# A change to a kernel

A Trainium2 kernel in raw Bass. Each change is traced through the code before it is run; then its result is given, and at the end why.

## The inputs

From the reference program:

~~~python
kernel_name = 'mk_conv_seq_d2_conv_nhwc768_r4_cd877f'
~~~

The reference program's inputs, by name, type and shape:

~~~text
x: float32 [8, 16, 16, 192]
L0_conv_qkv_w: float32 [192, 576]
L0_conv_qkv_b: float32 [576]
L0_conv_proj_w: float32 [192, 192]
L0_conv_proj_b: float32 [192]
L0_conv_rel_pos_h: float32 [27, 16]
L0_conv_rel_pos_w: float32 [27, 16]
L0_conv_norm1_w: float32 [192]
L0_conv_norm1_b: float32 [192]
L0_conv_norm2_w: float32 [192]
L0_conv_norm2_b: float32 [192]
L0_conv_fc1_w: float32 [192, 768]
L0_conv_fc1_b: float32 [768]
L0_conv_fc2_w: float32 [768, 192]
L0_conv_fc2_b: float32 [192]
L1_conv_wq: float32 [192, 576]
L1_conv_bq: float32 [576]
L1_conv_wk: float32 [192, 576]
L1_conv_bk: float32 [576]
L1_conv_wv: float32 [192, 576]
L1_conv_bv: float32 [576]
L1_conv_rel_pos_0: float32 [31, 48]
L1_conv_rel_pos_1: float32 [31, 48]
L1_conv_wo: float32 [576, 192]
L1_conv_bo: float32 [192]
L1_conv_ln1_scale: float32 [192]
L1_conv_ln1_offset: float32 [192]
L1_conv_ln2_scale: float32 [192]
L1_conv_ln2_offset: float32 [192]
L1_conv_w1: float32 [192, 768]
L1_conv_b1: float32 [768]
L1_conv_w2: float32 [768, 192]
L1_conv_b2: float32 [192]
~~~

## The kernel

This version passes the check below. Parts that the changes do not touch are left out, as marked.

~~~python
from contextlib import ExitStack
import numpy as np
import concourse.bass as bass
from concourse import mybir
F32 = mybir.dt.float32
F32R = mybir.dt.float32r
ALU = mybir.AluOpType
ACT = mybir.ActivationFunctionType
AX = mybir.AxisListType
P = 128
B, H, W, C = 8, 16, 16, 192
T = H * W
NT = T // P
CH = C // 2
MLP = 4 * C
NM = MLP // P
EPS = 1e-5
HEADS = 12
WS = 14
D0 = C // HEADS
D1 = 48
GH0 = CH // D0
NPAIR = HEADS // 2
N0 = WS * WS
HT0 = N0 // 2
# ... lines 26 to 31 stand in the diff
K1ROWS = K1REL + 2 * H
NEG = -1.0e30
L0_UNITS = [("main", 4 * q + j) if s == 0 else ("rem", 2 * q + j)
            for q in range(3) for s, j in ((0, 0), (0, 1), (1, 0), (0, 2), (0, 3), (1, 1))]
class Img:
    def __init__(self, pair, par):
        self.pair, self.par = pair, par
    def at(self, per, k):
        return self.pair * (2 * per) + (self.par * per + k)
    def counts(self, per, k):
        value = self.at(per, k)
        return not isinstance(value, int) or value > 0
# ... lines 44 to 46 left out
    def parity(self):
        return self.par % 2
    def next(self):
        return Img(self.pair, self.par + 1)
    def prev(self):
        return Img(self.pair, self.par - 1)
# ... lines 53 to 70 left out
def build(nc, a, out):
    with ExitStack() as ctx:
        def sb(name, shape, dt=F32):
            return ctx.enter_context(nc.sbuf_tensor(name, shape, dt))
# ... lines 75 to 79 left out
        def sem(name):
            return ctx.enter_context(nc.semaphore(name))
        bank = [ctx.enter_context(nc.psum_tensor(f"bank{i}", [P, 512], F32)) for i in range(8)]
        S_BANK, PT_BANK, O_BANK, G_BANK = bank[0:3], bank[3:5], bank[5], bank[6:8]
        Y_BANK = O_BANK
        x_all = sb("x_all", [P, B * NT, C])
# ... lines 86 to 93 stand in the diff
        late_shapes = {"fc1_0": (CH, 2, MLP), "fc1_1": (CH, 2, MLP),
# ... lines 95 to 101 stand in the diff
            letters = "abc"[:len(shape)]
            return view.rearrange(f"p ({' '.join(letters)}) -> p {' '.join(letters)}", **dict(zip(letters, shape)))
        wqkv0 = sb("wqkv0", [CH, 2, 3 * C])
# ... lines 105 to 109 left out
        wv1, wv1_low = whole_and_low("wv1", [CH, 2, HEADS * D1])
        wo1 = sb("wo1", [P, NPAIR, C])
        lnw = [sb(f"lnw{i}", [CH, 2]) for i in range(4)]
# ... lines 113 to 119 stand in the diff
        vb0 = sb("vb0", [P, 3])
        vb1 = sb("vb1", [P, NPAIR])
        obias = [sb(f"obias{l}", [P, C]) for l in range(2)]
# ... lines 123 to 141 left out
        xhat = sb("xhat", [P, NT, C])
        xnT, xnL = whole_and_low("xnT", [CH, 2, T])
# ... lines 144 to 157 stand in the diff
        VR0 = [carve(NREM, f"VR0_{i}", HEADS, 32) for i in range(2)]
        area = sb("area", [P, 2 * NT * HEADS * 64 + (8 + NPAIR) * T])
        PTm0 = area[0:HT0, 0:HEADS * 2 * N0].rearrange("p (h k q) -> p h k q", h=HEADS, k=2)
# ... lines 161 to 175 left out
        ld_norm = sem("ld_norm")
        ld_first = sem("ld_first")
# ... lines 178 to 184 stand in the diff
        zeroed_v = sem("zeroed_v")
        zeroed_even = sem("zeroed_even")
        zeroed_odd = sem("zeroed_odd")
# ... lines 188 to 194 left out
        kpad_done = sem("kpad_done")
# ... lines 196 to 200 left out
        def col(v, n, off=0, p=CH):
            return v[off:off + p * n].rearrange("(c p) -> p c", p=p)
# ... lines 203 to 206 left out
        def table_loads(i, name):
            r_, rep, d = relnat[i].shape
            return [(relnat[i], a[name].unsqueeze(1).broadcast_to([r_, rep, d]))]
        qkvb = a["L0_conv_qkv_b"]
        for_norm = [(ident[:], a["c_ident"])] + norm_loads(0, "L0_conv_norm1_w", "L0_conv_norm1_b")
# ... lines 212 to 219 stand in the diff
        later = [(fc1w[0][:], a["L0_conv_fc1_w"].rearrange("(c p) n -> p c n", p=CH)),
                 (fc2w[0][:], a["L0_conv_fc2_w"].rearrange("(m p) n -> p m n", p=P)),
# ... lines 222 to 233 left out
        for j in range(4):
            late.append((wproj0[32 * j:32 * j + D0, :, :],
                         a["L0_conv_proj_w"].rearrange("(q j d) n -> j d q n", j=4, d=D0)[j]))
            late.append((vb0[32 * j:32 * j + D0, :], qkvb[2 * C:].rearrange("(q j d) -> j d q", j=4, d=D0)[j]))
        for j in range(2):
# ... lines 239 to 251 stand in the diff
            eng.sem_inc(landed[name], 1)
        class Norm:
# ... lines 254 to 276 left out
            def dve_xhat(self, eng, n, transposed, per, k):
# ... lines 278 to 280 left out
                for t in range(NT):
                    nc.vector.tensor_scalar(xhat[:, t, :], self.x(n, t), lnag[:, t, 0:1], lnrs[:, t:t + 1],
                                            ALU.subtract, ALU.mult).then_inc(self.xhat, 1)
        class Mlp:
            def __init__(self, l, func, x_sem, done, last):
# ... lines 286 to 297 left out
            def act_weights(self, eng):
                whole, high, _ = fc1s[self.l]
                for half in (slice(0, MLP // 2), slice(MLP // 2, MLP)):
                    nc.scalar.copy(high[:, :, half], whole[:, :, half]).then_inc(self.whi, 1)
# ... lines 302 to 324 left out
            def dve_norm(self, eng, n):
# ... lines 326 to 328 left out
                for dst in (xnT, xnH):
                    nc.vector.tensor_scalar(dst[:, 1, :], G_BANK[1][0:CH, 0:T], lnw[2 * self.l + 1][:, 1:2],
                                            lnb[2 * self.l + 1][:, 1:2], ALU.mult, ALU.add).then_inc(self.xn[1], 1)
# ... lines 332 to 396 left out
            def run(self, eng, which, between=None, following=None):
# ... lines 398 to 458 left out
        class Attention:
            def __init__(self, l, x_before, done, units, pv_after):
# ... lines 461 to 470 left out
                self.s_rdy = sem(s + "scores")
                self.m_rdy = sem(s + "max")
                self.e_rdy = sem(s + "exp")
# ... lines 474 to 477 left out
                self.pv = sem(s + "values")
                self.ao = [sem(s + "aoA"), sem(s + "aoB")]
                self.y = sem(s + "proj")
# ... lines 481 to 488 stand in the diff
                    eng.wait_ge(self.e_rdy, n.at(self.NTL, used))
                self.emit_scores(eng, n, u).then_inc(self.s_rdy, 1)
            def score_tiles(self, u):
                rows, cols, k = self.tiles(u)[0][0], self.tiles(u)[0][1], len(self.tiles(u))
                return S_BANK[u % 3][0:rows, 0:k * cols].rearrange("p (t c) -> p t c", t=k)
            def dve_max(self, eng, n, u):
                eng.wait_ge(self.s_rdy, n.at(self.NU, u + 1))
# ... lines 496 to 498 left out
            def act_exp(self, eng, n, u):
                eng.wait_ge(self.m_rdy, n.at(self.NU, u + 1))
                if n.counts(self.NU, u - 2):
                    eng.wait_ge(self.t_rdy, n.at(self.NU, u - 2))
                sc = self.score_tiles(u)
                rows, k, cols = sc.shape
                for t in range(k):
                    nc.scalar.activation(Pb[u % 3][0:rows, t, 0:cols], sc[:, t, :], ACT.Exp,
                                         bias=nmax[0:rows, u % 3, t:t + 1],
                                         accum_out=esum[0:rows, u % 3, t:t + 1]).then_inc(self.e_rdy, 1)
            def dve_norm(self, eng, n, u):
                rows, _, keep = self.tiles(u)[0]
                k = len(self.tiles(u))
                eng.wait_ge(self.e_rdy, n.at(self.NTL, self.cum[u + 1]))
                nc.vector.reciprocal(rsum[0:rows, u % 3, 0:k], esum[0:rows, u % 3, 0:k]).then_inc(self.r_rdy, 1)
                eng.wait_ge(self.r_rdy, n.at(self.NU, u + 1))
                for t in range(k):
                    nc.vector.tensor_scalar(Pb[u % 3][0:rows, t, 0:keep], Pb[u % 3][0:rows, t, 0:keep],
                                            rsum[0:rows, u % 3, t:t + 1], None, ALU.mult).then_inc(self.p_rdy, 1)
            def pe_probsT(self, eng, n, u):
                eng.wait_ge(self.p_rdy, n.at(self.NTL, self.cum[u + 1]))
                m, v = (n, u - 2) if u >= 2 else (n.prev(), self.NU + u - 2)
                e = self.pt_engine(v)
                if m.counts(self.pt_cum[e][-1], self.pt_cum[e][v + 1]):
                    eng.wait_ge(self.pt[e], m.at(self.pt_cum[e][-1], self.pt_cum[e][v + 1]))
                if len(self.tiles(u)) == 1:
                    land(eng, "pe")
                self.emit_probsT(eng, n, u).then_inc(self.t_rdy, 1)
            def pt_out(self, eng, n, u, copy):
                eng.wait_ge(self.t_rdy, n.at(self.NU, u + 1))
# ... lines 529 to 531 left out
                copy(*self.pt_views(u)).then_inc(self.pt[self.pt_engine(u)], 1)
# ... lines 533 to 535 left out
            def pe_transpose_x(self, eng, n):
                for c in range(2):
                    self.g_free(eng, n, c, 0)
                    for t in range(NT):
                        eng.wait_ge(self.norm.xhat, n.at(NT, t + 1))
                        mm = nc.tensor.transpose(G_BANK[c][0:CH, t * P:(t + 1) * P],
                                                 xhat[:, t, c * CH:(c + 1) * CH], ident[:])
                    mm.then_inc(self.g_rdy[c], 1)
# ... lines 544 to 550 left out
            def dve_xn(self, eng, n):
# ... lines 552 to 555 left out
                nc.vector.tensor_scalar(xnT[:, 1, :], G_BANK[1][0:CH, 0:T], lnw[2 * self.l][:, 1:2],
                                        lnb[2 * self.l][:, 1:2], ALU.mult, ALU.add).then_inc(self.g_out[1], 1)
# ... lines 558 to 564 left out
            def pool_xbias(self, eng, n):
                s, v = self.norm.x_before(n)
                eng.wait_ge(s, v)
                if n.counts(1, 0):
                    eng.wait_ge(self.done, n.at(1, 0))
# ... lines 570 to 580 left out
            def run(self, eng, which, meanwhile=None, between={}, started=False, before_v=None, following=None):
# ... lines 582 to 604 left out
                def step(n, has_prev, has_next):
                    def ahead(u, k):
                        if u + k < self.NU:
                            return n, u + k
                        return (n.next(), u + k - self.NU) if has_next else None
# ... lines 610 to 630 left out
            def groups_at(self, n, u, has_prev):
                behind = u - self.VALUES_BEHIND
                if behind < 0:
                    return [(n.prev(), g) for g in self.pv_after.get(self.NU + behind, ())] if has_prev else []
                return [(n, g) for g in self.pv_after.get(behind, ())]
            def pe_slot(self, eng, n, u, has_prev, ahead):
                if ahead(u, 3):
                    self.pe_scores(eng, *ahead(u, 3))
                self.pe_probsT(eng, n, u)
                if u == 2 and ahead(self.NU - 1, 1):
                    self.pe_transpose_x(eng, n.next())
                for m, g in self.groups_at(n, u, has_prev):
                    self.pe_values(eng, m, g)
                if u == self.VALUES_BEHIND and has_prev:
                    self.pe_back(eng, n.prev())
# ... lines 646 to 685 left out
        class Attention0(Attention):
# ... lines 687 to 689 left out
            VALUES_BEHIND = 1
            def pt_engine(self, u):
                return int(self.units[u][0] == "rem" or u % 6 == 3)
# ... lines 693 to 716 stand in the diff
                if kind == "main":
                    for kc in range(2):
# ... lines 719 to 723 left out
            def pt_views(self, u):
                kind, h = self.units[u]
# ... lines 726 to 731 left out
            def pe_values(self, eng, n, q):
                p = n.parity
                for e in range(2):
                    eng.wait_ge(self.pt[e], n.at(self.pt_cum[e][-1], self.pt_cum[e][6 * q + 6]))
                if q == 0 and n.counts(1, 0):
                    eng.wait_ge(self.done, n.at(1, 0))
                if n.counts(9, 3 * q):
                    eng.wait_ge(self.ao[0], n.at(9, 3 * q))
                if n.counts(3, q):
                    eng.wait_ge(self.ao[1], n.at(3, q))
                for kc in range(2):
                    for j in range(4):
                        nc.tensor.matmul(O_BANK[32 * j:32 * j + 32, 0:N0], V0[p][:, kc, 4 * q + j, :],
                                         PTm0[:, 4 * q + j, kc, :], start=(kc == 0), stop=(kc == 1))
                for j in range(4):
                    mm = nc.tensor.matmul(O_BANK[32 * j:32 * j + 32, N0:T], VR0[p][:, 4 * q + j, :],
                                          PTr0[:, 2 * q + j // 2, RPAD * (j % 2):RPAD * (j % 2) + NREM],
                                          start=True, stop=True)
                mm.then_inc(self.pv, 1)
# ... lines 751 to 763 left out
            def dve_ao(self, eng, n, q):
# ... lines 765 to 768 left out
                nc.vector.tensor_copy(self.ao_view(q)[:, 0:WS, 0:WS],
                                      O_BANK[:, 0:N0].rearrange("p (r c) -> p r c", c=WS)).then_inc(self.ao[1], 1)
            def pe_back(self, eng, n):
                eng.wait_ge(self.ao[0], n.at(9, 9))
                eng.wait_ge(self.ao[1], n.at(3, 3))
                if n.counts(1, 0):
                    eng.wait_ge(self.done, n.at(1, 0))
                for t in range(NT):
                    for q in range(3):
                        mm = nc.tensor.matmul(Y_BANK[:, t * C:(t + 1) * C], AO0[:, q, t * P:(t + 1) * P],
                                              wproj0[:, q, :], start=(q == 0), stop=(q == 2))
                mm.then_inc(self.y, 1)
# ... lines 781 to 791 left out
            def dve_xn(self, eng, n):
# ... lines 793 to 796 left out
                nc.vector.tensor_scalar(*self.xn_views(1), lnw[0][:, 1:2], lnb[0][:, 1:2],
                                        ALU.mult, ALU.add).then_inc(self.xmain[1], 1)
# ... lines 799 to 805 left out
                                              xnT[:, c, :], start=(c == 0), stop=(c == 1))
                    mm.then_inc(self.g_rdy[b], 1)
# ... lines 808 to 815 stand in the diff
                                     bias=qb0[:, g:g + 1]).then_inc(self.g_out[0], 1)
# ... lines 817 to 824 stand in the diff
                for t in range(2):
                    self.g_free(eng, n, t, 4)
# ... lines 827 to 853 left out
            def pe_rel(self, eng, n, b):
                eng.wait_ge(self.g_out[0], n.at(6, 3))
                if isinstance(n.pair, int) and n.pair == 0:
                    eng.wait_ge(relw_h0_done, WS)
                    eng.wait_ge(relw_w0_done, WS)
# ... lines 859 to 861 left out
                for i in range(WS):
                    mm = nc.tensor.matmul(lines[:, i:H:WS, :], relw[1 - b][:, i, :, :].rearrange("k h w -> k (h w)"),
                                          qv[:, i:H:WS, :, :], start=True, stop=True)
# ... lines 865 to 887 stand in the diff
                    eng.wait_ge(self.g_out[0], n.at(6, 3))
                    land(eng, "sp")
                    eng.wait_ge(self.g_out[1], n.at(5, 3))
                    land(eng, "sp")
                    if n.counts(self.NU, -self.NU):
                        eng.wait_ge(self.s_rdy, n.at(self.NU, -self.NU))
                    land(eng, "sp")
                    if n.counts(6, -6):
# ... lines 896 to 903 stand in the diff
                    land(eng, "sp")
                    self.scatter_rel(eng, p, range(GH0 // 2) if n.index0() else range(GH0))
# ... lines 906 to 911 left out
            def pool_front(self, eng, n):
# ... lines 913 to 919 left out
                def gather(dst, src, semaphore):
                    v = src.rearrange("p h (r c) -> p h r c", c=W)
                    for lo, hi, r, c in cuts:
# ... lines 923 to 939 stand in the diff
                self.pe_fronts = {2: [self.pe_transpose_x], 3: each(self.pe_qk, (0,)), 4: each(self.pe_qk, (1,)),
                                  6: each(self.pe_rel, (1,)), 7: each(self.pe_rel, (0,)), 10: [self.pe_v]}
# ... lines 942 to 945 left out
        class Attention1(Attention):
# ... lines 947 to 949 left out
            VALUES_BEHIND = 1
# ... lines 951 to 954 left out
            def emit_scores(self, eng, n, u):
                p = n.parity
                if u == 0:
                    eng.wait_ge(self.scat, n.at(64, 64))
                    eng.wait_ge(self.relscat, n.at(64, 64))
# ... lines 960 to 974 left out
            def pe_values(self, eng, n, q):
                p = n.parity
                for e in range(2):
                    eng.wait_ge(self.pt[e], n.at(self.pt_cum[e][-1], self.pt_cum[e][2 * q + 2]))
                if q == 0 and n.counts(1, 0):
                    eng.wait_ge(self.done, n.at(1, 0))
                if n.counts(NPAIR, q):
                    eng.wait_ge(self.ao[0], n.at(NPAIR, q))
                for kc in range(2):
                    for j in range(2):
                        mm = nc.tensor.matmul(O_BANK[64 * j:64 * j + 64, 0:T], V1[p][:, kc, 2 * q + j, :],
                                              PT1[:, (2 * q + j) % 4, kc, :], start=(kc == 0), stop=(kc == 1))
                mm.then_inc(self.pv, 1)
            def act_ao(self, eng, n, q):
                eng.wait_ge(self.pv, n.at(NPAIR, q + 1))
                if n.counts(1, 0):
                    eng.wait_ge(self.y, n.at(1, 0))
                nc.scalar.copy(AO1[:, q, :], O_BANK[:, 0:T]).then_inc(self.ao[0], 1)
            def dve_ao(self, eng, n, q):
                pass
            def pe_back(self, eng, n):
                eng.wait_ge(self.ao[0], n.at(NPAIR, NPAIR))
                if n.counts(1, 0):
                    eng.wait_ge(self.done, n.at(1, 0))
                for t in range(NT):
                    for q in range(NPAIR):
                        mm = nc.tensor.matmul(Y_BANK[:, t * C:(t + 1) * C], AO1[:, q, t * P:(t + 1) * P],
                                              wo1[:, q, :], start=(q == 0), stop=(q == NPAIR - 1))
                mm.then_inc(self.y, 1)
            def act_xn(self, eng, n):
# ... lines 1005 to 1008 left out
                for dst, done in ((xnT, self.x_whole[0]), (xnH, self.g_out[0])):
                    nc.scalar.activation(dst[:, 0, :], G_BANK[0][0:CH, 0:T], ACT.Identity,
                                         scale=lnw[2][:, 0:1], bias=lnb[2][:, 0:1]).then_inc(done, 1)
            def dve_xn(self, eng, n):
# ... lines 1013 to 1016 left out
                for dst, done in ((xnT, self.x_whole[1]), (xnH, self.g_out[1])):
                    nc.vector.tensor_scalar(dst[:, 1, :], G_BANK[1][0:CH, 0:T], lnw[2][:, 1:2], lnb[2][:, 1:2],
                                            ALU.mult, ALU.add).then_inc(done, 1)
# ... lines 1020 to 1048 left out
            def pe_v(self, eng, n, t):
                half = HEADS * D1 // 2
# ... lines 1051 to 1084 left out
            def rel_views(self, b, s):
                rows = slice(64 * s, 64 * s + 64)
                src = G_BANK[b][rows, 0:8 * 48]
                dst = self.reld[rows, :, :].rearrange("p g (r c) -> p g r c", c=W)
# ... lines 1089 to 1091 left out
            def act_rel(self, eng, n):
                eng.wait_ge(self.g_rdy[0], n.at(10, 8))
                if n.counts(64, 0):
                    eng.wait_ge(self.relscat, n.at(64, 0))
                    eng.wait_ge(self.relscat_w, n.at(64, 0))
                for s in range(2):
                    nc.scalar.copy(*self.rel_views(0, s)).then_inc(self.g_out[0], 1)
            def dve_rel(self, eng, n):
                eng.wait_ge(self.g_rdy[1], n.at(10, 8))
                if n.counts(64, 0):
                    eng.wait_ge(self.relscat, n.at(64, 0))
# ... lines 1103 to 1105 left out
            def sp(self, eng):
                def image(n):
                    p = n.parity
                    if n.counts(self.NU, -self.NU):
                        eng.wait_ge(self.s_rdy, n.at(self.NU, -self.NU))
# ... lines 1111 to 1113 left out
                    for j in range(2):
                        eng.dma_start(Q1[p][0:D1, j:HEADS:2, :], self.qd[D1 * j:D1 * (j + 1), :, :]).then_inc(self.scat, 16)
                    eng.wait_ge(self.g_out[1], n.at(11, 7))
                    land(eng, "sp")
                    for j in range(2):
                        eng.dma_start(K1[p][0:D1, j:HEADS:2, :], self.kd[D1 * j:D1 * (j + 1), :, :]).then_inc(self.scat, 16)
# ... lines 1120 to 1128 left out
            def scatter_rel(self, eng, n, halves):
                for s in halves:
                    for j in range(2):
                        at = K1REL + H * (s // 2)
                        first = 6 * (s % 2) + j
                        eng.dma_start(Q1[n.parity][at:at + H, first:first + 5:2, :],
                                      self.reld[32 * s + H * j:32 * s + H * (j + 1), :, :])\
                           .then_inc((self.relscat, self.relscat_w)[s // 2], 16)
            def pool_front(self, eng, n):
                if n.counts(self.NU, -self.NU):
                    eng.wait_ge(self.s_rdy, n.at(self.NU, -self.NU))
# ... lines 1140 to 1143 left out
            def start(self, eng, which, mlp, part):
# ... lines 1145 to 1153 left out
                    self.norm.dve_xhat(eng, n, self.g_rdy[1], 10, -9)
                else:
# ... lines 1156 to 1162 stand in the diff
                self.pe_fronts = {2: [self.pe_transpose_x], 3: each(self.pe_qk, (0, 1, 2)), 4: each(self.pe_qk, (3, 4)),
                                  5: each(self.pe_qk, (5,)) + [self.pe_rel], 7: each(self.pe_v, (0,)),
# ... lines 1165 to 1171 left out
        a0 = Attention0(0, lambda n: (ld_x0 if n.index0() else ld_x, 16), xdone[0], L0_UNITS, {6 * q + 5: [q] for q in range(3)})
# ... lines 1173 to 1180 left out
            if i:
                eng.wait_ge(xdone[i - 1], B)
# ... lines 1183 to 1189 stand in the diff
        tab_bank = O_BANK
        relw_spec = ((WS, GH0, blk0), (WS, GH0, blk0), (H, 2, blk1), (W, 2, blk1))
        def spread(engine, i):
            win, heads, blk = relw_spec[i]
# ... lines 1194 to 1202 left out
        def pe_meanwhile(pe):
# ... lines 1204 to 1207 left out
            for l, (w, k) in enumerate(((wproj0, 3), (wo1, NPAIR))):
                for q in range(k):
                    mm = nc.tensor.matmul(O_BANK[:, l * C:(l + 1) * C], vbc[l][:, q, :], w[:, q, :],
# ... lines 1211 to 1219 stand in the diff
                nc.vector.tensor_copy(reltab[i][:], tab_bank[0:CH, 32 * i:32 * i + 31]).then_inc(prep_dve, 1)
# ... lines 1221 to 1228 stand in the diff
                nc.vector.tensor_tensor(obias[l][:], O_BANK[:, l * C:(l + 1) * C], obias[l][:], ALU.add)\
                  .then_inc(obias_done, 1)
# ... lines 1231 to 1233 left out
        def act_weights1(act, n):
            if weights_at(n) is not None:
                whole, high, _ = attention1_weights[weights_at(n)]
                nc.scalar.copy(high, whole).then_inc(w1_high, 1)
# ... lines 1238 to 1248 left out
        def _(sp):
            sp.dma_start(x_all[:, 0:NT, :], x_view[:, 0:NT, :]).then_inc(ld_x0, 16)
            for dst, src in for_norm:
                sp.dma_start(dst, src).then_inc(ld_norm, 16)
            for dst, src in first:
# ... lines 1254 to 1269 stand in the diff
                sp.dma_start(dst, src).then_inc(ld_rows1, 16)
            a1.sp(sp)
            for n in range(B):
                sp.wait_ge(xdone[3], n + 1)
                sp.dma_start(out_view[:, bass.ds(n * NT, NT), :], x_all[:, bass.ds(n * NT, NT), :]).then_inc(out_done, 16)
            sp.wait_ge(out_done, 16 * B)
# ... lines 1276 to 1297 stand in the diff
                pool.wait_ge(ld_const, 16 * len(first_rows))
            a0.run_pool(pool, following=lambda e: m0.norm.pool_rstd(e, Img(0, 0)), before_front=tables)
# ... lines 1300 to 1310 left out
        def _(pe):
            pe.wait_ge(ld_norm, 16 * len(for_norm))
            def tables(pe):
                pe.wait_ge(ld_first, 16 * len(first))
# ... lines 1315 to 1319 left out
            pe.wait_ge(relw_done, H + W)
# ... lines 1321 to 1325 left out
            a1.run(pe, "pe", started=True, before_v=v_space, following=lambda e, part: m1.start(e, "pe", a1, part))
            stage_start(pe, 3)
# ... lines 1328 to 1335 stand in the diff
            def scatter_first(act):
                act.wait_ge(a0.g_out[0], 4)
                act.wait_ge(a0.g_out[1], 4)
                a0.scatter_rel(act, 0, range(GH0 // 2, GH0))
                act.wait_ge(zeroed_v, 4)
# ... lines 1341 to 1346 left out
            a1.run(act, "act", m1.act_weights, started=True, following=lambda e, part: m1.start(e, "act", a1, part))
            stage_start(act, 3)
# ... lines 1349 to 1355 stand in the diff
                dve.wait_ge(prep_pe, 2)
                for i in (0, 1):
                    nc.vector.tensor_copy(reltab[i][:], tab_bank[0:CH, 32 * i:32 * i + 27]).then_inc(prep_dve, 1)
# ... lines 1359 to 1370 stand in the diff
            a1.run(dve, "dve", started=True, following=lambda e, part: m1.start(e, "dve", a1, part))
            stage_start(dve, 3)
# ... lines 1373 to 1406 left out
~~~

## The check

Each version is built for the chip and then run in the instruction-level simulator with its race detector on. The run must end, and the outputs must be finite and agree with the reference within bounds. A version can fail by a data race, a semaphore race, a deadlock, NaN or inf, wrong values, a read of memory that it has not written, or a refusal by the build. The simulator fills memory that was never written with NaN and refuses most reads of bytes that still belong to an earlier tile. The race detector takes semaphore waits and drains, with what follows from them, as order. Queue order serves between TensorE's matmuls and transposes, except in the row-tile case below; on another engine it does not order a compute instruction's write after an earlier compute instruction's read, whatever the distance. It also counts as data races, when nothing orders them, two engines on one PSUM bank and 32-partition quadrant, reads included; two matmuls from different row tiles of one tiling mode into one bank and quadrant; and two Pool instructions in which different Q7 cores both read or both write the same 16 partitions, the cores being counted from each operand's start partition. A wait on an engine's compute instruction covers its earlier compute instructions. Most reads of SBUF or PSUM bytes last written under another tensor's name are refused, padding included.

## Change 1, to the kernel above

~~~diff
--- before.py
+++ after.py
@@ -26,6 +26,7 @@
 NREM = T - N0
 EDGE = H - WS
 RPAD = 64
+HALF = P // 2
 K0ROWS = D0 + 2 * WS
 KR0ROWS = K0ROWS + 3
 K1REL = D1
@@ -86,8 +87,8 @@
         x_view = a["x"].rearrange("b (t r) w c -> (r w) (b t) c", t=NT)
         out_view = out.rearrange("b (t r) w c -> (r w) (b t) c", t=NT)
         ident = sb("ident", [P, P])
-        early_sizes = {"KP0": HEADS * N0, "QR0_0": HEADS * RPAD, "QR0_1": HEADS * RPAD, "KR0_0": HEADS * NREM,
-                       "KR0_1": HEADS * NREM, "V0_0": 2 * HEADS * 32, "V0_1": 2 * HEADS * 32,
+        early_sizes = {"KP0": NPAIR * N0, "QR0_0": NPAIR * RPAD, "QR0_1": NPAIR * RPAD, "KR0_0": NPAIR * NREM,
+                       "KR0_1": NPAIR * NREM, "V0_0": 2 * HEADS * 32, "V0_1": 2 * HEADS * 32,
                        "VR0_0": HEADS * 32, "VR0_1": HEADS * 32,
                        "relw_h0": WS * GH0 * WS, "relw_w0": WS * GH0 * WS}
         early = lent("early", [P, sum(early_sizes.values())])
@@ -95,7 +96,7 @@
                        "wq1": (CH, 2, HEADS * D1), "wk1": (CH, 2, HEADS * D1), "wv1": (CH, 2, HEADS * D1)}
         high = {name: sb(f"{name}_high", list(shape), F32R) for name, shape in late_shapes.items()}
         relw1 = [sb("relw_h1", [CH, H, 2, H]), sb("relw_w1", [CH, W, 2, W])]
-        sb("early_rest", [P, sum(early_sizes.values()) - sum(s_[1] * s_[2] for s_ in late_shapes.values()) - 2 * H * 2 * H])
+        assert sum(early_sizes.values()) <= sum(s_[1] * s_[2] for s_ in late_shapes.values()) + 2 * H * 2 * H
         def carve(rows, name, *shape):
             at = sum(list(early_sizes.values())[:list(early_sizes).index(name)])
             view = early[0:rows, at:at + early_sizes[name]]
@@ -113,7 +114,7 @@
         lnb = [sb(f"lnb{i}", [CH, 2]) for i in range(4)]
         qb0 = sb("qb0", [CH, 2])
         kb0 = sb("kb0", [CH, 2])
-        kpad0 = sb("kpad0", [D0, HEADS])
+        kpad0 = sb("kpad0", [HALF + D0, NPAIR])
         qb1 = sb("qb1", [CH, NPAIR])
         kb1 = sb("kb1", [CH, NPAIR])
         fc1b = [sb(f"fc1b{l}", [P, NM]) for l in range(2)]
@@ -144,14 +145,17 @@
         xnH = sb("xnH", [CH, 2, T], F32R)
         xns = (xnT[:], xnH[:], xnL[:])
         xbias = sb("xbias", [P, NT, C])
-        Q1 = [sb(f"Q_{i}", [K1ROWS, HEADS, T]) for i in range(2)]
-        K1 = [sb(f"K_{i}", [K1ROWS, HEADS, T]) for i in range(2)]
-        Q0, K0 = Q1, K1
-        dense = [sb("dense_q", [CH, NPAIR, T]), sb("dense_k", [CH, NPAIR, T])]
+        QK = [sb(f"QK_{i}", [P, 2 * HEADS, T]) for i in range(2)]
+        Q1 = [qk[0:K1ROWS, 0:HEADS, :] for qk in QK]
+        K1 = [qk[0:K1ROWS, HEADS:2 * HEADS, :] for qk in QK]
+        Q0 = [qk[:, 0:NPAIR, :] for qk in QK]
+        K0 = [qk[:, NPAIR:HEADS, :] for qk in QK]
+        dense = sb("dense", [CH, 2 * NPAIR, T])
         rel_dense = sb("rel_dense", [P, 3, T])
-        QR0 = [carve(K1ROWS, f"QR0_{i}", HEADS, RPAD) for i in range(2)]
-        KR0 = [carve(K1ROWS, f"KR0_{i}", HEADS, NREM) for i in range(2)]
-        KP0 = carve(K1ROWS, "KP0", HEADS, N0)
+        QR0 = [carve(P, f"QR0_{i}", NPAIR, RPAD) for i in range(2)]
+        KR0 = [carve(P, f"KR0_{i}", NPAIR, NREM) for i in range(2)]
+        KP0 = carve(P, "KP0", NPAIR, N0)
+        k_const, q_const = sb("k_const", [HALF, T]), sb("q_const", [HALF, T])
         xr0 = sb("xr0", [CH, 2, NREM])
         xm0 = rel_dense[0:CH].rearrange("p g t -> p (g t)")[:, 0:2 * N0].rearrange("p (c t) -> p c t", c=2)
         V0 = [carve(HT0, f"V0_{i}", 2, HEADS, 32) for i in range(2)]
@@ -178,7 +182,8 @@
         ld_w = sem("ld_w")
         ld_later = sem("ld_later")
         ld_zeroed = sem("ld_zeroed")
-        ld_odd = sem("ld_odd")
+        ld_rows0 = sem("ld_rows0")
+        zeroed_const = sem("zeroed_const")
         ld_const = sem("ld_const")
         zeroed = sem("zeroed")
         zeroed_pad = sem("zeroed_pad")
@@ -212,8 +217,9 @@
         first = [(wqkv0[:], a["L0_conv_qkv_w"].rearrange("(c p) n -> p c n", p=CH)),
                  (flip27[:], a["c_flip27"]), (blk0[:], a["c_blk0"])]
         first += table_loads(0, "L0_conv_rel_pos_h") + table_loads(1, "L0_conv_rel_pos_w")
-        first += [(qb0[:], col(qkvb, 2)), (kb0[:], col(qkvb, 2, C)),
-                  (kpad0[:], qkvb[C:2 * C].rearrange("(h d) -> d h", d=D0))]
+        first += [(qb0[:], col(qkvb, 2)), (kb0[:], col(qkvb, 2, C))]
+        first += [(kpad0[HALF * j:HALF * j + D0, :], qkvb[C:2 * C].rearrange("(i j d) -> j d i", j=2, d=D0)[j])
+                  for j in range(2)]
         rest = [(flip[:], a["c_flip31"]), (blk1[:], a["c_blk1"])]
         rest += table_loads(2, "L1_conv_rel_pos_0") + table_loads(3, "L1_conv_rel_pos_1")
         rest += [(obias[0][:], bcast(a["L0_conv_proj_b"])), (obias[1][:], bcast(a["L1_conv_bo"]))]
@@ -239,13 +245,16 @@
             late.append((wo1[64 * j:64 * j + D1, :, :],
                          a["L1_conv_wo"].rearrange("(q j d) n -> j d q n", j=2, d=D1)[j]))
             late.append((vb1[64 * j:64 * j + D1, :], a["L1_conv_bv"].rearrange("(q j d) -> j d q", j=2, d=D1)[j]))
-        def per_head(v):
-            return v.unsqueeze(1).broadcast_to([v.shape[0], HEADS, v.shape[1]])
-        def constant_rows(i):
-            return [(KR0[i][D0:KR0ROWS], per_head(a["c_hotrem"])), (QR0[i][K0ROWS:KR0ROWS], per_head(a["c_qwin"])),
-                    (K1[i][D0:K0ROWS], per_head(a["c_hot0"]))]
-        first_rows = [(KP0[D0:KR0ROWS], per_head(a["c_hotpad"]))] + constant_rows(0)
-        late_odd = constant_rows(1)
+        def per_head(v, heads=HEADS):
+            return v.unsqueeze(1).broadcast_to([v.shape[0], heads, v.shape[1]])
+        def at_remainder(tile, table, first):
+            e, v = EDGE * WS, tile[K0ROWS:KR0ROWS, :].rearrange("p (r c) -> p r c", c=W)
+            for lo, hi, r, c in ((0, e, slice(0, WS), slice(WS, W)), (e, 2 * e, slice(WS, H), slice(0, WS)),
+                                 (2 * e, NREM, slice(WS, H), slice(WS, W))):
+                yield (v[:, r, c], table[first:first + 3, lo:hi].rearrange("p (r c) -> p r c", c=c.stop - c.start))
+        first_rows = [(KP0[at + D0:at + KR0ROWS], per_head(a["c_hotpad"], NPAIR)) for at in (0, HALF)]
+        operand_rows = [(k_const[D0:K0ROWS, :], a["c_hot0"]), *at_remainder(k_const, a["c_hotrem"], 2 * WS),
+                        *at_remainder(q_const, a["c_qwin"], 0)]
         rows1 = [(K1[i][K1REL:K1ROWS], per_head(a["c_hot1"])) for i in range(2)]
         landed = {e: sem(f"landed_{e}") for e in ("pe", "dve", "pool", "sp")}
         def land(eng, name):
@@ -481,8 +490,6 @@
                 self.xb = sem(s + "xbias")
                 self.g_rdy = [sem(s + "g0"), sem(s + "g1")]
                 self.g_out = [sem(s + "g0out"), sem(s + "g1out")]
-                self.scat = sem(s + "scatter")
-                self.relscat = sem(s + "relscat")
             def pe_scores(self, eng, n, u):
                 used = self.cum[u - 2] if u >= 2 else self.cum[self.NU + u - 2] - self.NTL
                 if n.counts(self.NTL, used):
@@ -693,24 +700,48 @@
             def tiles(self, u):
                 return [(P, N0, N0)] * 2 if self.units[u][0] == "main" else [(P, NREM + N0, NREM)]
             def emit_scores(self, eng, n, u):
-                kind, h = self.units[u]
+                h = self.units[u][1]
                 p = n.parity
-                if u == 0:
-                    eng.wait_ge(self.scat, n.at(16 * 2 * GH0, 16 * 2 * GH0))
-                    eng.wait_ge(self.relscat, n.at(16 * 2 * GH0, 16 * 2 * GH0))
-                if kind == "main":
-                    k = K0[p][:, h, :].rearrange("k (r c) -> k r c", c=W)[:, 0:WS, 0:WS]
-                    for t in range(2):
-                        mm = nc.tensor.matmul(S_BANK[u % 3][:, t * N0:(t + 1) * N0],
-                                              Q0[p][:, h, t * P:(t + 1) * P], k, start=True, stop=True)
-                    return mm
                 eng.wait_ge(self.gath, n.at(6, 6))
                 land(eng, "pe")
-                for j in range(2):
-                    for keys, lo, hi in ((KR0[p], 0, NREM), (KP0, NREM, NREM + N0)):
-                        mm = nc.tensor.matmul(S_BANK[u % 3][RPAD * j:RPAD * (j + 1), lo:hi],
-                                              QR0[p][0:KR0ROWS, 2 * h + j, :], keys[0:KR0ROWS, 2 * h + j, :], start=True, stop=True)
+                for keys, lo, hi in ((KR0[p], 0, NREM), (KP0, NREM, NREM + N0)):
+                    for j in range(2):
+                        rows = slice(HALF * j, HALF * (j + 1))
+                        mm = nc.tensor.matmul(S_BANK[u % 3][rows, lo:hi], QR0[p][rows, h, :], keys[rows, h, :],
+                                              start=True, stop=True)
                 return mm
+            def pe_scores(self, eng, n, u):
+                if u % 3 == 2:
+                    super().pe_scores(eng, n, u)
+                if u % 3:
+                    return
+                p, i = n.parity, u // 3
+                used = self.cum[u - 1] if u else -self.NTL + self.cum[self.NU - 1]
+                if n.counts(self.NTL, used):
+                    eng.wait_ge(self.e_rdy, n.at(self.NTL, used))
+                if i < 3:
+                    eng.wait_ge(self.scat[i], n.at(16 * 2, 16 * 2))
+                    eng.wait_ge(self.relscat[i], n.at(16 * 4, 16 * 4))
+                for t in range(2):
+                    for j in range(2):
+                        rows = slice(HALF * j, HALF * (j + 1))
+                        k = K0[p][rows, i, :].rearrange("k (r c) -> k r c", c=W)[:, 0:WS, 0:WS]
+                        mm = nc.tensor.matmul(S_BANK[(u + j) % 3][:, t * N0:(t + 1) * N0],
+                                              Q0[p][rows, i, t * P:(t + 1) * P], k, start=True, stop=True)
+                        if t == 1:
+                            mm.then_inc(self.s_rdy, 1)
+            def pe_slot(self, eng, n, u, has_prev, ahead):
+                if u % 3 == 2 and ahead(u, 3):
+                    self.pe_scores(eng, *ahead(u, 3))
+                self.pe_probsT(eng, n, u)
+                if u % 3 == 0 and ahead(u, 3):
+                    self.pe_scores(eng, *ahead(u, 3))
+                if u == 2 and ahead(self.NU - 1, 1):
+                    self.pe_transpose_x(eng, n.next())
+                for m, g in self.groups_at(n, u, has_prev):
+                    self.pe_values(eng, m, g)
+                if u == self.VALUES_BEHIND and has_prev:
+                    self.pe_back(eng, n.prev())
             def emit_probsT(self, eng, n, u):
                 kind, h = self.units[u]
                 pb, ptb = Pb[u % 3], PT_BANK[u % 2]
@@ -808,8 +839,9 @@
             def act_q(self, eng, n, g):
                 eng.wait_ge(self.g_rdy[0], n.at(6, 2 + g))
                 if g == 0:
-                    if n.counts(16 * 2 * GH0, 0):
-                        eng.wait_ge(self.scat, n.at(16 * 2 * GH0, 0))
+                    if n.counts(1, 0):
+                        for i in range(3):
+                            eng.wait_ge(self.scat[i], n.at(16 * 2, 0))
                     if n.counts(6, 0):
                         eng.wait_ge(self.g_rdy[0], n.at(6, 0))
                 nc.scalar.activation(self.qd[:, g, :], G_BANK[0][0:CH, 0:T], ACT.Identity,
@@ -817,8 +849,9 @@
             def dve_k(self, eng, n, g):
                 eng.wait_ge(self.g_rdy[1], n.at(5, 2 + g))
                 if g == 0:
-                    if n.counts(16 * 2 * GH0, 0):
-                        eng.wait_ge(self.scat, n.at(16 * 2 * GH0, 0))
+                    if n.counts(1, 0):
+                        for i in range(3):
+                            eng.wait_ge(self.scat[i], n.at(16 * 2, 0))
                 nc.vector.tensor_scalar(self.kd[:, g, :], G_BANK[1][0:CH, 0:T], kb0[:, g:g + 1], D0 ** -0.5,
                                         ALU.add, ALU.mult).then_inc(self.g_out[1], 1)
             def pe_v(self, eng, n):
@@ -865,23 +898,26 @@
                 mm.then_inc(self.g_rdy[b], 1)
             def dve_rel(self, eng, n):
                 eng.wait_ge(self.g_rdy[1], n.at(5, 4))
-                if n.counts(16 * 2 * GH0, 0):
-                    eng.wait_ge(self.relscat, n.at(16 * 2 * GH0, 0))
+                if n.counts(1, 0):
+                    for i in range(3):
+                        eng.wait_ge(self.relscat[i], n.at(16 * 4, 0))
                 m = GH0 * WS
                 nc.vector.tensor_copy(self.reld[0].rearrange("p g (r c) -> p g r c", c=W),
                                       G_BANK[1][0:m, :].rearrange("p (r g c) -> p g r c", g=2, c=W)).then_inc(self.g_out[1], 1)
             def act_rel(self, eng, n):
                 eng.wait_ge(self.g_rdy[0], n.at(6, 4))
-                if n.counts(16 * 2 * GH0, 0):
-                    eng.wait_ge(self.relscat, n.at(16 * 2 * GH0, 0))
+                if n.counts(1, 0):
+                    for i in range(3):
+                        eng.wait_ge(self.relscat[i], n.at(16 * 4, 0))
                 m = GH0 * WS
                 nc.scalar.copy(self.reld[1].rearrange("p g (r c) -> p g r c", c=W),
                                G_BANK[0][0:m, :].rearrange("p (c g r) -> p g r c", g=2, r=H)).then_inc(self.g_out[0], 1)
             def scatter_rel(self, eng, p, heads):
                 for h in heads:
                     for i in range(2):
-                        eng.dma_start(Q0[p][D0 + i * WS:D0 + (i + 1) * WS, h:HEADS:GH0, :],
-                                      self.reld[i][h * WS:(h + 1) * WS, :, :]).then_inc(self.relscat, 16)
+                        at = HALF * (h % 2) + D0 + i * WS
+                        eng.dma_start(Q0[p][at:at + WS, h // 2:NPAIR:3, :],
+                                      self.reld[i][h * WS:(h + 1) * WS, :, :]).then_inc(self.relscat[h // 2], 16)
             def sp(self, eng, after_first):
                 def image(n):
                     p = n.parity
@@ -896,8 +932,9 @@
                         eng.wait_ge(self.gath, n.at(6, -6))
                     land(eng, "sp")
                     for h in range(GH0):
-                        for src, dst in ((self.qd, Q0), (self.kd, K0)):
-                            eng.dma_start(dst[p][0:D0, h:HEADS:GH0, :], src[h * D0:(h + 1) * D0, :, :]).then_inc(self.scat, 16)
+                        at = HALF * (h % 2)
+                        eng.dma_start(QK[p][at:at + D0, h // 2:2 * NPAIR:3, :],
+                                      dense[h * D0:(h + 1) * D0, 0:4, :]).then_inc(self.scat[h // 2], 16)
                     eng.wait_ge(self.g_out[1], n.at(5, 4))
                     land(eng, "sp")
                     eng.wait_ge(self.g_out[0], n.at(6, 4))
@@ -923,17 +960,21 @@
                         nc.gpsimd.tensor_copy(dst[:, :, lo:hi].rearrange("p h (r c) -> p h r c", c=c.stop - c.start),
                                               v[:, :, r, c]).then_inc(semaphore, 1)
                 gather(xr0[:, :, :], xnT[:, :, :], self.xgath)
-                eng.wait_ge(self.scat, n.at(16 * 2 * GH0, 16 * 2 * GH0))
+                for i in range(3):
+                    eng.wait_ge(self.scat[i], n.at(16 * 2, 16 * 2))
                 if n.counts(self.NU, -self.NU):
                     eng.wait_ge(self.s_rdy, n.at(self.NU, -self.NU))
                 land(eng, "pool")
-                gather(KR0[p][0:D0], K0[p][0:D0], self.gath)
-                eng.wait_ge(self.relscat, n.at(16 * 2 * GH0, 16 * 2 * GH0))
+                gather(KR0[p], K0[p], self.gath)
+                for i in range(3):
+                    eng.wait_ge(self.relscat[i], n.at(16 * 4, 16 * 4))
                 land(eng, "pool")
-                gather(QR0[p][0:K0ROWS], Q0[p][0:K0ROWS], self.gath)
+                gather(QR0[p], Q0[p], self.gath)
             def setup(self):
-                self.qd, self.kd = dense[0][:, 0:2, :], dense[1][:, 0:2, :]
-                self.reld = [dense[i][0:GH0 * WS, 2:4, :] for i in range(2)]
+                self.qd, self.kd = dense[:, 0:2, :], dense[:, 2:4, :]
+                self.reld = [dense[0:GH0 * WS, 4 + 2 * i:6 + 2 * i, :] for i in range(2)]
+                self.scat = [sem(f"a0_scatter{i}") for i in range(3)]
+                self.relscat = [sem(f"a0_relscat{i}") for i in range(3)]
                 self.gath = sem("a0_gather")
                 self.xmain = [sem("a0_xm0"), sem("a0_xm1")]
                 self.xgath = sem("a0_xgather")
@@ -1156,7 +1197,8 @@
                     eng.wait_ge(mlp.h, NM * B)
                     (self.act_xn if which == "act" else self.dve_xn)(eng, n)
             def setup(self):
-                self.qd, self.kd, self.reld = dense[0][:], dense[1][:], rel_dense[:]
+                self.qd, self.kd, self.reld = dense[:, 0:NPAIR, :], dense[:, NPAIR:, :], rel_dense[:]
+                self.scat, self.relscat = sem("a1_scatter"), sem("a1_relscat")
                 self.relscat_w = sem("a1_relscat_w")
                 self.x_whole = [sem("a1_x0"), sem("a1_x1")]
                 self.xl = sem("a1_xl")
@@ -1183,7 +1225,12 @@
         ctx.enter_context(nc.allow_non_contiguous_dma(reason="bias vectors to columns, a few KB once"))
         block = ctx.enter_context(nc.Block())
         zero_weights = [vb0, wproj0, vb1, wo1]
-        zero_pad = [QR0[i][0:K0ROWS, :, NREM:RPAD] for i in range(2)]
+        zero_pad = [KP0] + [QR0[i][:, :, NREM:RPAD] for i in range(2)]
+        def constant_rows(eng, copy, src, dst, done, count):
+            for half in range(2):
+                copy(dst[HALF * half:HALF * (half + 1)], src[:].unsqueeze(1).broadcast_to([HALF, NPAIR, T]))                    .then_inc(done, 1)
+                if count:
+                    eng.wait_ge(done, count + half)
         zero_v = VR0 + V0
         vbc = [area[:, 0:3 * P].rearrange("p (q m) -> p q m", q=3),
                area[:, 3 * P:(3 + NPAIR) * P].rearrange("p (q m) -> p q m", q=NPAIR)]
@@ -1211,9 +1258,9 @@
                                           start=(q == 0), stop=(q == k - 1))
                 mm.then_inc(prep_pe, 1)
             pe.wait_ge(obias_done, 2)
-            pe.wait_ge(kpad_done, 1)
+            pe.wait_ge(kpad_done, 2)
             pe.wait_ge(ld_const, 16 * len(first_rows))
-            pe.wait_ge(zeroed_pad, 2)
+            pe.wait_ge(zeroed_pad, 3)
         def dve_meanwhile(dve):
             dve.wait_ge(prep_pe, 4)
             for i in (2, 3):
@@ -1221,8 +1268,9 @@
             dve.wait_ge(ld_zeroed, 16 * len(late))
             for l, (v, k) in enumerate(((vb0, 3), (vb1, NPAIR))):
                 nc.vector.tensor_copy(vbc[l], v[:].unsqueeze(2).broadcast_to([P, k, P])).then_inc(prep_dve, 1)
-            nc.vector.tensor_scalar(KP0[0:D0], kpad0[:].unsqueeze(2).broadcast_to([D0, HEADS, N0]), D0 ** -0.5, None,
-                                    ALU.mult).then_inc(kpad_done, 1)
+            for at in (0, HALF):
+                nc.vector.tensor_scalar(KP0[at:at + D0], kpad0[at:at + D0].unsqueeze(2).broadcast_to([D0, NPAIR, N0]),
+                                        D0 ** -0.5, None, ALU.mult).then_inc(kpad_done, 1)
             dve.wait_ge(prep_pe, 6)
             dve.wait_ge(ld_w, 16 * len(rest))
             for l in range(2):
@@ -1254,16 +1302,13 @@
                 sp.dma_start(dst, src).then_inc(ld_first, 16)
             sp.dma_start(x_all[:, NT:, :], x_view[:, NT:, :]).then_inc(ld_x, 16)
             sp.wait_ge(zeroed, len(zero_weights))
-            sp.wait_ge(zeroed_even, 2)
+            sp.wait_ge(zeroed_even, 4)
             for dst, src in late:
                 sp.dma_start(dst, src).then_inc(ld_zeroed, 16)
             def load_later():
-                sp.wait_ge(zeroed_odd, 2)
-                for dst, src in late_odd:
-                    sp.dma_start(dst, src).then_inc(ld_odd, 16)
+                sp.wait_ge(zeroed_odd, 4)
                 for dst, src in later:
                     sp.dma_start(dst, src).then_inc(ld_later, 16)
-                sp.wait_ge(ld_odd, 16 * len(late_odd))
             a0.sp(sp, load_later)
             stage_start(sp, 1)
             for dst, src in rows1:
@@ -1276,22 +1321,22 @@
         @block.gpsimd
         def _(pool):
             nc.gpsimd.memset(mhalf[:], -0.5).then_inc(prep_pool, 1)
-            nc.gpsimd.memset(Q1[0][:], 0.0).then_inc(zeroed_even, 1)
             for z in zero_weights:
                 nc.gpsimd.memset(z[:], 0.0).then_inc(zeroed, 1)
             for z in zero_pad:
                 nc.gpsimd.memset(z, 0.0).then_inc(zeroed_pad, 1)
             pool.wait_ge(prep_pool, 1)
             def tables(pool):
-                pool.wait_ge(zeroed_pad, 2)
-                pool.wait_ge(zeroed_even, 2)
+                pool.wait_ge(zeroed_pad, 3)
                 for dst, src in first_rows:
                     pool.dma_start(dst, src).then_inc(ld_const, 16)
                 pool.wait_ge(a0.norm.xhat, NT)
                 for z in zero_v:
                     nc.gpsimd.memset(z[:], 0.0).then_inc(zeroed_v, 1)
-                for z in (K1[1], Q1[1]):
-                    nc.gpsimd.memset(z[:], 0.0).then_inc(zeroed_odd, 1)
+                pool.wait_ge(zeroed_v, 4)
+                pool.wait_ge(ld_rows0, 16 * len(operand_rows))
+                constant_rows(pool, nc.gpsimd.tensor_copy, k_const, K0[1], zeroed_odd, 1)
+                constant_rows(pool, nc.gpsimd.tensor_copy, q_const, Q0[1], zeroed_odd, 3)
                 pool.wait_ge(prep_dve, 2)
                 for instruction in spread(nc.gpsimd, 1):
                     instruction.then_inc(relw_w0_done, 1)
@@ -1328,8 +1373,13 @@
             m1.run(pe, "pe")
         @block.scalar
         def _(act):
+            act.wait_ge(zeroed_const, 2)
+            for dst, src in operand_rows:
+                act.dma_start(dst, src).then_inc(ld_rows0, 16)
             for dst, src in rest:
                 act.dma_start(dst, src).then_inc(ld_w, 16)
+            act.wait_ge(ld_rows0, 16 * len(operand_rows))
+            constant_rows(act, nc.scalar.copy, q_const, Q0[0], zeroed_even, 0)
             act.wait_ge(ld_norm, 16 * len(for_norm))
             def loaded(act):
                 act.wait_ge(ld_first, 16 * len(first))
@@ -1349,7 +1399,8 @@
             m1.run(act, "act")
         @block.vector
         def _(dve):
-            nc.vector.memset(K1[0][:], 0.0).then_inc(zeroed_even, 1)
+            for z in (k_const, q_const):
+                nc.vector.memset(z[:], 0.0).then_inc(zeroed_const, 1)
             dve.wait_ge(ld_norm, 16 * len(for_norm))
             def tables(dve):
                 dve.wait_ge(ld_first, 16 * len(first))
@@ -1359,12 +1410,15 @@
                 dve.wait_ge(prep_dve, 2)
                 for instruction in spread(nc.vector, 0):
                     instruction.then_inc(relw_h0_done, 1)
+            def constant_keys(dve):
+                dve.wait_ge(ld_rows0, 16 * len(operand_rows))
+                constant_rows(dve, nc.vector.tensor_copy, k_const, K0[0], zeroed_even, 0)
             def zeros_there(dve):
                 dve.wait_ge(zeroed_v, 4)
             def start_mlp0(dve, part):
                 dve.wait_ge(ld_later, 16 * len(later))
                 m0.start(dve, "dve", a0, part)
-            a0.run(dve, "dve", dve_meanwhile, {2: tables, 6: zeros_there},
+            a0.run(dve, "dve", dve_meanwhile, {0: constant_keys, 2: tables, 6: zeros_there},
                    following=start_mlp0)
             stage_start(dve, 1)
             m0.run(dve, "dve", dve_tables1, following=lambda e, part: a1.start(e, "dve", m0, part))
~~~

### Trace

1. The hunks in order.
- `HALF = 64`.
- `early_sizes`: KP0, QR0, KR0 shrink from 12 to 6 heads; the `early_rest` filler becomes an assert.
- `kpad0` becomes [80, 6], loaded by two DMAs at partitions 0 and 64.
- Q1/K1/Q0/K0 become views of `QK` [128, 24, 256]; `dense` is one tensor [96, 12, 256]; QR0/KR0/KP0 take 128 rows; new `k_const`, `q_const` [64, 256].
- `ld_odd` goes; `ld_rows0`, `zeroed_const` come.
- `first_rows` is two DMAs into KP0; `operand_rows` is seven DMAs into the constants.
- `scat`, `relscat` move into each `setup`, three each for layer 0.
- `emit_scores` (remainder units), `pe_scores` and `pe_slot` are rewritten with 64-row operands; S_BANK.
- `act_q`, `dve_k`, `dve_rel`, `act_rel`, `scatter_rel`, `sp`, `pool_front`: new counts and destinations.
- `zero_pad` gains KP0; `constant_rows`; `kpad_done` 2, `zeroed_pad` 3, `zeroed_even` 4, `zeroed_odd` 4.
- The Pool and DVE memsets of Q1/K1 go; constant copies on ACT, DVE and Pool come.

2. The assert. The early total is 1176 + 768 + 720 + 1536 + 768 + 2352 = 7320 floats. The old total was 7320 + 1176 + 768 + 720 = 9984, and the old filler size was that total minus the right-hand side. The visible late shapes fc1_0, fc1_1 (1536 each) and wq1, wk1, wv1 (1152 each) give 6528, plus 1024 = 7552; any entries left out only add. 7320 <= 7552 holds. QK takes 2 × 24 × 256 floats per partition, as four [·, 12, 256] tensors did; the constants add 2 KiB and the filler goes.

3. Scatter counts. In `sp`, h = 0..5 gives one DMA each on `scat[h // 2]`: two per semaphore, 32 per image, matching `n.at(16 * 2, 16 * 2)`. The destination `h // 2:12:3` has 4 slots; for h = 3 these are 1, 4, 7, 10 at partitions 64..79, against `dense[48:64, 0:4]` = q g0, q g1, k g0, k g1. Head 6g + h = 3 lands in pair 1, half 1, and head 9 in pair 4, half 1; slots 7 and 10 are K0 pairs 1 and 4. The mapping agrees. `scatter_rel` gives 2 heads × 2 tables = 4 DMAs = 64 per `relscat[i]`, matching `16 * 4`. For image 0, SP covers h = 0..2 and ACT h = 3..5, so `relscat[1]` gets 32 from each and only the full 64 is waited for.

4. Unit order. L0_UNITS for q = 0 is main0, main1, rem0, main2, main3, rem1. So u % 3 == 2 is a remainder unit with pair h = u // 3, and u, u+1 are heads 2i, 2i+1 with i = u // 3. `pe_scores` at u = 0, 3, …, 15 emits both and increments `s_rdy` twice at t == 1, j = 0 then j = 1. In `pe_slot`, slot 0 emits units 3 and 4, slot 2 unit 5, slot 3 units 6 and 7: `s_rdy` still counts in unit order, 18 per image.

5. Deadlock in the new slot? Scores for u = 3 wait `e_rdy >= cum[2]`, the exps of units 0 and 1, which held banks 0 and 1. `act_exp` of unit 1 waits `m_rdy` (scores of unit 1, issued earlier) and `t_rdy` at u − 2 < 0. For u = 9: `cum[8]` needs the exp of unit 7, which waits `t_rdy >= 5`; `pe_probsT(6)` precedes it in slot 6. No cycle shows; the prologue in `run` is left out.

6. Main-unit banks. For u = 0: (t0, j0) writes S_BANK[0] with operands from partitions 0..63, (t0, j1) writes S_BANK[1] with operands from 64..127, then the same at columns 196..391. The Trainium skill, page "TensorE: Matmul & The Clock Gate", says the row tile position follows where `lhsT`/`rhs` start, so j = 0 is row tile 0 and j = 1 row tile 64. Each bank is written by a single row tile across all four quadrants. Within this call the tiles stay apart by bank.

7. Remainder unit, inside one call. For u = 2, j = 0 writes S_BANK[2] partitions 0..63 from row tile 0, and j = 1 partitions 64..127 from row tile 64: one bank, quadrants 0–1 against 2–3. The check counts bank and quadrant together, and these quadrants are disjoint. Columns 0:60 and 60:256 fit in 512. K = 64, M = RPAD = 64, output start 0 or 64: legal positions.

8. Across calls: can different row tiles meet in one bank and quadrant? S_BANK[0] always holds u % 3 == 0 (row tile 0), S_BANK[1] u % 3 == 1 (row tile 64), S_BANK[2] the fixed split of step 7. So each bank × quadrant sees one row tile for all of layer 0's attention. Reuse is also ordered: u = 5 waits `e_rdy` at `cum[3]`, which follows unit 2's scores through `s_rdy` and `m_rdy`. PT_BANK, O_BANK and G_BANK are other banks.

9. First writers of the operands. The matmuls now read all 64 rows per half. Q0[0] is written whole by ACT `constant_rows`, K0[0] by DVE, K0[1] and Q0[1] by Pool, all under `QK_i`; `k_const`/`q_const` are memset by DVE, then loaded after `act.wait_ge(zeroed_const, 2)`, and each copier waits `ld_rows0 >= 112`. SP waits `zeroed_even >= 4` before `a0.sp` and `zeroed_odd >= 4` in `load_later`, before parity 1 scatters; ACT's `scatter_first` follows its own copy, writes only Q0[0], and waits `a0.g_out[0] >= 4`, raised by ACT's later compute instructions, which covers the copy. `zeroed_even` is fed by two engines, yet only the total 4 is awaited. KP0 is memset whole; the Pool DMAs follow `zeroed_pad >= 3`. The DVE write to `KP0[at:at + D0]` needs that memset too: it follows `dve.wait_ge(ld_zeroed, ...)`, which follows `zeroed >= 4`, but the KP0 memset comes after those in the Pool queue. Another chain? `dve_meanwhile` runs after DVE work on image 0; `zeros_there` waits `zeroed_v >= 4` at key 6, later Pool memsets, which covers the earlier ones if it precedes `meanwhile`. That order is in lines left out.

10. Pool neighbours. `constant_rows` reads `src` twice with the same cores-from-start layout and waits after every copy: counts 1, 2, 3, 4. `pool.wait_ge(zeroed_v, 4)` precedes the first. Gathers read and write from partition 0, each core on its own 16. KR0 and QR0[:, :, 0:60] are written whole by the gathers; QR0 columns 60:64 by the memset.

11. Values. K0 rows 44..46 hold `c_hotrem` only at remainder positions, so the main keys `[0:WS, 0:WS]` see zeros and the Q rows 44..46 add nothing. KR0 rows 16..43 now come from `c_hot0` at remainder positions in place of `c_hotrem[0:28]`; whether these tables agree is not printed. Rows 47..63 are zero on both sides.

12. Layer 1 aliasing. The old code memset all of Q1[i] and K1[i]; layer 1 writes K1 rows 0..47 by scatter and 48..79 by `rows1`, Q1 rows 0..47 and 48..79 by its scatters, so K1ROWS = 80 is fully written. K1 now occupies slots 12..23, unused in layer 0, and `rows1` covers them. `dense` slots 8..11 are first written by layer 1 itself.

13. Weighing. Counts, mappings, banks and first writers close on printed lines. The riskiest new accesses are the two row tiles in S_BANK[2], closed by `rows = slice(HALF * j, HALF * (j + 1))` on both output and operands, and the DVE write into KP0 against the new Pool memset, whose order rests on lines left out. No printed line shows a certain fault; the forecast is a pass, with a data race on KP0 the chief alternative.

Verdict before the run: it passes the check (chance of passing: 57 in 100).

### Result

The version passed the check. It also gave the right result on a Trainium2 chip.

## Why change 1 passed

A near version failed with a data race:

~~~text
RaceCondition: Serialization hazard (Pool instruction with Q7 core 4 reading SBUF partitions 64-79 then Pool instruction with Q7 core 0 reading SBUF partitions 64-79): the earlier instruction is Pool instruction #45 and engine Pool is only synchronized with Pool instructions through #14 when the current instruction issues; two Q7 cores both reading, or both writing, the same 16 SBUF partitions at the same time can corrupt data and hang the Pool engine (seen on trn2 hardware). Make the Pool engine wait for the earlier instruction's completion before it issues the current one.
Earlier instruction:
[cut]
~~~

From that version to this one (the hunks that bear on the fault; 14 others are left out):

~~~diff
--- before.py
+++ after.py
@@ -966,11 +966,9 @@
                     eng.wait_ge(self.s_rdy, n.at(self.NU, -self.NU))
                 land(eng, "pool")
-                for at in (0, HALF):
-                    gather(KR0[p][at:at + D0], K0[p][at:at + D0], self.gath)
+                gather(KR0[p], K0[p], self.gath)
                 for i in range(3):
                     eng.wait_ge(self.relscat[i], n.at(16 * 4, 16 * 4))
                 land(eng, "pool")
-                for at in (0, HALF):
-                    gather(QR0[p][at:at + K0ROWS], Q0[p][at:at + K0ROWS], self.gath)
+                gather(QR0[p], Q0[p], self.gath)
             def setup(self):
                 self.qd, self.kd = dense[:, 0:2, :], dense[:, 2:4, :]
@@ -1228,5 +1226,10 @@
         block = ctx.enter_context(nc.Block())
         zero_weights = [vb0, wproj0, vb1, wo1]
-        zero_pad = [rem_operands]
+        zero_pad = [KP0] + [QR0[i][:, :, NREM:RPAD] for i in range(2)]
+        def constant_rows(eng, copy, src, dst, done, count):
+            for half in range(2):
+                copy(dst[HALF * half:HALF * (half + 1)], src[:].unsqueeze(1).broadcast_to([HALF, NPAIR, T]))                    .then_inc(done, 1)
+                if count:
+                    eng.wait_ge(done, count + half)
         zero_v = VR0 + V0
         vbc = [area[:, 0:3 * P].rearrange("p (q m) -> p q m", q=3),
~~~

The easiest place to break is `pool_front`, where the operands now sit in halves at partitions 0 and 64. `gather(KR0[p], K0[p], self.gath)` and `gather(QR0[p], Q0[p], self.gath)` take all 128 partitions from start 0, so core k reads partitions 16k to 16k+15 in every copy, as it does in the `xr0` gather. The deciding rule comes from the check and the message: cores are counted from the operand's start partition, and two different cores may not both read, or both write, the same 16 partitions without a wait or an explicit drain between them.

The near version ran `for at in (0, HALF): gather(KR0[p][at:at + D0], K0[p][at:at + D0], ...)`. At `at = 64`, core 0 reads partitions 64-79, which matches the later instruction of the message in core, access and partitions. The earlier one, #45, has core 4 on 64-79, likely a copy of `gather(xr0[:, :, :], xnT[:, :, :], self.xgath)` over partitions 0..95. The printed waits between them are on `scat` and `s_rdy`. The kernel before the change also gathered only from partition 0.

Whole-tile gathers also carry the constant rows, hence `k_const` and `q_const`. `gath` stays at 2 × 3 = 6 per image, as before the change, where the near version's four gathers give 4 × 3 = 12. The Pool writes in `constant_rows` that start at partition 64 are separated by `eng.wait_ge(done, count + half)`, values 1 to 4.

The trace in hindsight. Step 10 decided it: gathers start at partition 0, and `constant_rows` waits after every Pool copy. Step 13 ranked the S_BANK[2] split and KP0 above the Pool gathers, where the near version failed.

Resting on left-out lines: step 5 (prologue of `run`), step 9 (the DVE write into KP0 after the Pool memset) and step 12 (the calls of the layer 1 `scatter_rel` and the wait on `ld_rows1`). The race detector reported nothing, so the passing version has no KP0 race. Correct outputs, on the chip as well, settle step 11's doubt about `c_hot0` against `c_hotrem`.

To carry over. When a change moves Pool operands to a start partition other than 0, count the Q7 cores from each operand's start. Then check that no two Pool instructions, neighbouring or not, put two different cores on the same 16 partitions, both reading or both writing, without a wait that covers the earlier one or an explicit drain between them.
